# Stacked graph layers with layer normalisation over a dense 5120-node adjacency

A Trainium2 kernel in raw Bass, and a series of changes to it. Each change is traced through the code, then its result is given.

The kernel runs one stream per engine and orders them only by semaphores. SP loads the adjacency in seven column groups; in each group PE turns ten units chunk by chunk through four `turned` banks, ACT copies the chunks into the three slots of `staged`, PE multiplies from there, and SP stores the turned copy to `adj_t`. Each group also builds `t_acc`, which ACT copies (`copy_t`), PE turns (`turn_t`) and ACT places in `t_cur` (`take_t`). Afterwards a planned step loop makes five passes over `adj_t`, accumulating rows in open PSUM banks. Rows of passes 0 and 3 are normalised and multiplied by weights: pass 0 goes through two `weigh_bank` banks in two batches, which DVE and ACT read in opposite bank order, handing over by `mult_read` and `weigh_saved`.

## The inputs

The reference program's inputs, by name, type and shape:

~~~text
x: float32 [5120, 64]
adj: float32 [5120, 5120]
L0_gnn_W_u: float32 [64, 64]
L0_gnn_diag_u: float32 [2048]
L0_gnn_par_u: float32 [2]
L0_gnn_W_i: float32 [64, 64]
L0_gnn_diag_i: float32 [3072]
L0_gnn_par_i: float32 [2]
L0_gnn_ln_gamma: float32 [64]
L0_gnn_ln_beta: float32 [64]
L2_gnn_weights: float32 [4, 64, 64]
L2_gnn_bias: float32 [64]
L3_gnn_W: float32 [64, 64]
L3_gnn_b: float32 [64]
~~~

## The kernel

This version passes the check below. Parts that the changes do not touch are left out, as marked.

~~~python
import concourse.bass as bass
from concourse import mybir
from contextlib import ExitStack
import numpy as np
F32 = mybir.dt.float32
ALU = mybir.AluOpType
ACT = mybir.ActivationFunctionType
AX = mybir.AxisListType
P = 128
N = 5120
D = 64
U = 2048
B = 512
SUB = B // P
NB = N // B
NT = N // P
ROWS = NB // 2
CH = 2 * SUB
PAIR = 2 * B
COLS = NT // 2
PER_ROW = CH // 2
CHUNKS = 6
GW = CHUNKS * P
NG = -(-N // GW)
CHUNKS_LAST = NT - (NG - 1) * CHUNKS
TURN_BANKS = 4
TURN_EARLY = {3: 0, 5: 1, 8: 2}
SUMS_AHEAD = 4
X_PARTS = [(0, 2), (2, 5), (5, 10)]
PASSES = 5
STAGED = 3
EARLY_SLOTS = 1
LATE_SLOTS = 4
SLOTS = EARLY_SLOTS + NB + LATE_SLOTS
OPEN_BANKS = 5
EPS = 1e-5
UNIT_WORDS = CHUNKS // 2 * PAIR
TILE_WORDS = 2 * PAIR
class Chain:
    def __init__(self, eng, sem):
        self.eng, self.sem, self.n = eng, sem, 0
    def step(self, ins):
        ins.then_inc(self.sem, 1)
        self.n += 1
        self.eng.wait_ge(self.sem, self.n)
LAG = [7, 7, 7, 12]
NORM, MAKE, WEIGH = 3, 4, 5
READY = [9, 3, 3, 8, None]
WEIGHED = (0, 3)
# ... lines 50 to 133 left out
    def used_no(self, n):
        return self.dual_no.get(n, self.own_no[n])
    def row_at(self, step, delay, *passes):
        r = self.ended.get(step - delay)
        return [] if r is None or self.rows[r][0] not in passes else [r]
def gnn_stack(nc, x_d, adj_d, wu_d, du_d, pu_d, wi_d, di_d, pi_d, gam_d, bet_d, w2_d, b2_d, w3_d, b3_d, out_d):
    plan = Plan()
    ctx = ExitStack()
    with ctx:
        def sb(name, shape, dt=F32, stack=ctx):
            return stack.enter_context(nc.sbuf_tensor(name, shape, dt))
        def sem(name):
            return ctx.enter_context(nc.semaphore(name))
        adj_t = nc.dram_tensor("adj_t", (ROWS, P, NT * PAIR), F32, kind="Internal").ap()
        staged = sb("staged", [P, STAGED * UNIT_WORDS])
        X = sb("X", [P, NT, D])
        E = sb("E", [P, NT, D])
# ... lines 151 to 178 left out
        S = [cen[1][:, i * SUB:(i + 1) * SUB, :] for i in range(2)]
# ... lines 180 to 182 left out
        R = sb("R", [P, NT, D])
# ... lines 184 to 191 left out
        turned = [ctx.enter_context(nc.psum_tensor(f"turned{i}", [P, B], F32)) for i in range(TURN_BANKS)]
        acc = [ctx.enter_context(nc.psum_tensor(f"acc{i}", [P, B], F32)) for i in range(2)]
        t_acc = ctx.enter_context(nc.psum_tensor("t_acc", [P, B], F32))
        t_rows = ctx.enter_context(nc.psum_tensor("t_rows", [P, B], F32))
# ... lines 196 to 238 left out
        y_read = sem("y_read")
        rows_ready = sem("rows_ready")
        source_ready = sem("source_ready")
        feat_turned = sem("feat_turned")
        feat_copied = sem("feat_copied")
        feat_mult = sem("feat_mult")
        mult_read = sem("mult_read")
        weigh_saved = sem("weigh_saved")
        x_ready = sem("x_ready")
        deg_ready = sem("deg_ready")
        dis_ready = sem("dis_ready")
        out_ready = sem("out_ready")
        out_stored = [sem(f"out_stored{i}") for i in range(2)]
        dve_step = sem("dve_step")
        pool_step = sem("pool_step")
        adj_v = adj_d.rearrange("(m a p) k -> p m a k", a=SUB, p=P)
        x_v = x_d.rearrange("(t p) d -> p t d", p=P)
        out_v = out_d.rearrange("(m a p) d -> p m a d", a=CH, p=P)
        FEATURES = [R, E, C2, C1, R]
        UNITS = 2 * ROWS
        END_V = 2 * ROWS + 6
        LN_START = [("start", m) for m in range(NB)]
        LN_H = []
        for v in range(END_V + 1):
            if v % 2 == 1 and 0 <= v - 3 < 2 * ROWS:
                LN_H.append(("h", (v - 3) // 2))
            if v % 2 == 1 and 0 <= v - 7 < 2 * ROWS:
                LN_H.append(("x", (v - 7) // 2))
        LN_PASS = [(p, m) for p, m in plan.rows if p in WEIGHED]
        LN_NO = {x: i for i, x in enumerate(LN_START + LN_H + LN_PASS)}
        CENTRED_NO = {x: i for i, x in enumerate([x for x in LN_START + LN_H + LN_PASS if x[0] != "h"])}
        Y_READ_NO = {}
        for r, (p, m) in enumerate(plan.rows):
            if p != 2:
                Y_READ_NO[r] = len(Y_READ_NO) + 1
        def features_no(p, m):
            return m + 1 if p == 0 else ROWS + plan.row_no[p - 1, m] + 1
        def mult_no(r, batch=0):
            q = plan.weigh_no[r]
            return 2 * q + batch + 1 if q < ROWS else ROWS + q + 1
        def read_no(r, batch=0, half=0):
            q = plan.weigh_no[r]
            return 4 * q + 2 * batch + half + 1 if q < ROWS else 3 * ROWS + q + 1
        def slot(n):
            return n % SLOTS
        def chunks(g):
            return CHUNKS_LAST if g == NG - 1 else CHUNKS
        def chunk_no(g, u, i):
            return g * (UNITS * CHUNKS) + u * chunks(g) + i
        def unit_no(g, u):
            return g * UNITS + u
        def raw_of(g, m):
            return raw_last[:, m] if g == NG - 1 else raw[:, m]
        def staged_of(g, u):
            i = unit_no(g, u) % STAGED
            return staged[:, i * UNIT_WORDS:i * UNIT_WORDS + chunks(g) * B]
        def stored_by(g, u):
            return stored[unit_no(g, u) % STAGED], 16 * (unit_no(g, u) // STAGED + 1)
        SUMS = [(0, m) for m in range(SUMS_AHEAD)]
        for g in range(NG):
            for u in range(UNITS):
                if g == 0 and SUMS_AHEAD + u < NB:
                    SUMS.append((0, SUMS_AHEAD + u))
# ... lines 302 to 305 left out
        SUM_NO = {x: i + 1 for i, x in enumerate(SUMS)}
        def of(m):
            return slice(m * SUB, (m + 1) * SUB)
        def of_pair(m):
            return slice(m * CH, (m + 1) * CH)
        def over_features(v, n=CH):
            return v.unsqueeze(2).broadcast_to([P, n, D])
        def over_nodes(v, n=CH):
            return v[:, :].unsqueeze(1).broadcast_to([P, n, D])
        def every_other(v, batch, odd):
            return v[:, batch * SUB:(batch + 1) * SUB, :].rearrange("p (i e) d -> p i e d", e=2)[:, :, odd, :]
        def weigh_view(odd):
            return weigh_bank[odd][:, :].rearrange("p (i w d) -> p i w d", i=2, w=4)
        ego_turning = [acc[0][:, 0:SUB * D], t_rows[:, 0:SUB * D]]
        ego_product = acc[1][:, 0:SUB * D].rearrange("p (a d) -> p a d", d=D)
        N_STEPS = plan.steps
        TOTAL_UNITS = NG * UNITS
        block = ctx.enter_context(nc.Block())
        @block.sync
        def _(sp):
            def load_x(i):
                t = slice(X_PARTS[i][0] * SUB, X_PARTS[i][1] * SUB)
                sp.dma_start(X[:, t, :], x_v[:, t, :]).then_inc(x_in[i], 16)
            def load_first(m):
                sp.dma_start(raw[:, m], adj_v[:, m, :, 0:GW]).then_inc(raw_in[m], 16)
            load_x(0)
            sp.dma_start(diag_rows[0:U // P, :], du_d.rearrange("(t p) -> t p", p=P)).then_inc(diag_in, 16)
            sp.dma_start(diag_rows[U // P:NT, :], di_d.rearrange("(t p) -> t p", p=P)).then_inc(diag_in, 16)
            load_x(1)
            load_first(0)
# ... lines 336 to 338 left out
            def store(g, u):
                sp.wait_ge(chunk_copied, chunk_no(g, u, chunks(g)))
                at = (g * CHUNKS + u % 2 * (chunks(g) // 2)) * PAIR
                sp.dma_start(adj_t[u // 2, :, at:at + chunks(g) * B], staged_of(g, u)).then_inc(stored_by(g, u)[0], 16)
            def load_next(g, m):
                sp.wait_ge(chunk_turned, chunk_no(g, m // 2 * 2 + 1, chunks(g)))
                sp.wait_ge(deg_summed, SUM_NO[g, m])
                src = adj_v[:, m, :, (g + 1) * GW:(g + 1) * GW + chunks(g + 1) * P]
                sp.dma_start(raw_of(g + 1, m), src).then_inc(raw_in[m], 16)
            def load_turned(n):
                p, m, k, dual = plan.tiles[n]
                sp.dma_start(whole[slot(n)], adj_t[m, :, k * TILE_WORDS:(k + 1) * TILE_WORDS]).then_inc(whole_in[slot(n)], 16)
            def first_load(n):
                p, m, k, dual = plan.tiles[n]
                g = (2 * k + 1) // CHUNKS
                for u in (2 * m, 2 * m + 1):
                    sp.wait_ge(*stored_by(g, u))
                load_turned(n)
# ... lines 357 to 381 left out
        def _(pe):
            def multiply(v, t, tile, count, bank, start, stop):
                for c in range(count):
                    for h in range(2):
                        last = nc.tensor.matmul(bank[h * D:(h + 1) * D, :], v[:, t + c, :],
                                                tile[:, (2 * c + h) * B:(2 * c + h + 1) * B],
                                                start=start and c == 0, stop=stop and c == count - 1)
                return last
            def products_for_t(g, m):
                pe.wait_ge(raw_in[m], g * 16 + 16)
                columns = chunks(g) * P // 2
                for a in range(SUB):
                    for h in range(2):
                        last = nc.tensor.matmul(t_acc[h * D:(h + 1) * D, 0:columns], E[:, m * SUB + a, :],
                                                raw_of(g, m)[:, a, h * columns:(h + 1) * columns],
                                                start=(m == 0 and a == 0), stop=(m == NB - 1 and a == SUB - 1))
                if m == NB - 1:
                    last.then_inc(t_done, 1)
            def turn_unit(g, u, some):
                for i in some:
                    q = chunk_no(g, u, i)
                    if q >= TURN_BANKS:
                        pe.wait_ge(chunk_copied, q - (TURN_BANKS - 1))
                    c, h = u % 2 * (chunks(g) // 2) + i // 2, i % 2
                    for a in range(SUB):
                        b, sub = divmod(2 * a + h, SUB)
                        last = nc.tensor.transpose(turned[q % TURN_BANKS][:, a * P:(a + 1) * P],
                                                   raw_of(g, u // 2 * 2 + b)[:, sub, c * P:(c + 1) * P], ident[:, :])
                    last.then_inc(chunk_turned, 1)
            pe.wait_ge(made, 3)
            pe.wait_ge(diag_in, 16 * 2)
            nc.tensor.transpose(t_rows[:, 0:NT], diag_rows, ident[0:NT, 0:NT]).then_inc(diag_turned, 1)
            for m in range(NB + 2):
                if m < NB:
                    pe.wait_ge(ego_ready, m + 1)
                    if m >= 2:
                        pe.wait_ge(ego_copied, m - 1)
                    if m == 1:
                        pe.wait_ge(diag_ready, 1)
                    for i in range(2):
                        last = nc.tensor.transpose(ego_turning[m % 2][:, i * P:(i + 1) * P],
                                                   S[m % 2][:, 2 * i:2 * i + 2, :].rearrange("p a d -> p (a d)"), ident[:, :])
                    last.then_inc(ego_turned, 1)
                if 1 <= m <= NB:
                    r = m - 1
                    if r == 0:
                        pe.wait_ge(early_in, 16 * 6)
                    pe.wait_ge(ego_copied, r + 1)
                    if r >= 1:
                        pe.wait_ge(e_ready, r)
                    for i in range(2):
                        last = nc.tensor.matmul(ego_product[:, 2 * i:2 * i + 2, :], ego_t[r % 2][:, i * P:(i + 1) * P],
                                                w_in[:, 0 if r * B < U else 1, :], start=True, stop=True)
                    last.then_inc(ego_mult, 1)
                if m >= 2:
# ... lines 437 to 440 left out
            def turn_t(g):
                pe.wait_ge(t_copied, g + 1)
                for b in range(chunks(g) // 2):
                    last = nc.tensor.transpose(t_rows[:, b * P:(b + 1) * P], t_t[:, b * P:(b + 1) * P], ident[:, :])
                last.then_inc(t_turned, 1)
            def end_of_layer(v):
                m = (v - 2) // 2
                if v % 2 == 0 and 0 <= m < ROWS:
                    pe.wait_ge(h_added, (NG - 1) * ROWS + m + 1)
                    if m >= 2:
                        pe.wait_ge(squared, LN_NO["h", m - 2] + 1)
                    for a in range(SUB):
                        last = nc.tensor.matmul(aux[m % 2][:, a * P:(a + 1) * P], h_acc[:, m, a * P:(a + 1) * P],
                                                centring[:, :], start=True, stop=True)
                    last.then_inc(h_rows, 1)
                if v == 2 * ROWS + 2:
                    pe.wait_ge(squared, LN_NO["h", ROWS - 1] + 1)
            def group(g):
                for u in range(UNITS):
                    following = (g, u + 1) if u + 1 < UNITS else (g + 1, 0)
                    turns = following[0] < NG and following not in [(0, early) for early in TURN_EARLY.values()]
                    if u == 0 and g > 0:
                        products_for_t(g, NB - 1)
                    if turns:
                        turn_unit(*following, range(TURN_BANKS))
                    if u == 0:
                        turn_t(g)
                    if turns:
                        turn_unit(*following, range(TURN_BANKS, chunks(following[0])))
                    if u == 0:
                        pe.wait_ge(t_ready, g + 1)
                    pe.wait_ge(chunk_copied, chunk_no(g, u, chunks(g)))
                    pair = g * ROWS + u // 2
                    if u % 2 == 0 and pair >= 2:
                        pe.wait_ge(h_added, pair - 1)
                    multiply(t_cur, u % 2 * (chunks(g) // 2), staged_of(g, u), chunks(g) // 2, acc[pair % 2],
                             u % 2 == 0, u % 2 == 1).then_inc(used, 1)
                    if g + 1 < NG and u >= 1:
                        products_for_t(g + 1, u - 1)
                    if g + 1 == NG:
                        end_of_layer(u)
# ... lines 482 to 484 left out
            def open_wait(group):
                before = plan.bank_before[group]
                if before and before[0] == "own":
                    pe.wait_ge(y_saved, plan.row_no[before[1:]] + 1)
                elif before:
                    pe.wait_ge(part_saved, plan.part_no[before[1:]] + 1)
            for s in range(N_STEPS):
                if UNITS + s <= END_V:
                    end_of_layer(UNITS + s)
                n = plan.step_tile[s]
                if n is not None:
                    p, m, k, dual = plan.tiles[n]
                    pe.wait_ge(whole_in[slot(n)], 16 * (n // SLOTS + 1))
                    pe.wait_ge(rows_ready, features_no(p, k // PER_ROW))
                    first, last_one = plan.first_own[p, m] == n, plan.last_own[p, m] == n
                    if first:
# ... lines 501 to 503 left out
                for r in plan.row_at(s, 1, *range(PASSES)):
                    pe.wait_ge(y_saved, r + 1)
                    if r >= 1:
                        p, m = plan.rows[r - 1]
                        if p == 2:
                            pe.wait_ge(rows_ready, features_no(3, m))
                        else:
                            pe.wait_ge(y_read, Y_READ_NO[r - 1])
                    for a in range(SUB):
                        last = nc.tensor.transpose(y_rows_bank[:, a * P:(a + 1) * P], y_sb[r % 2][:, a * P:(a + 1) * P],
                                                   ident[:, :])
                    last.then_inc(y_rows, 1)
                for r in plan.row_at(s, WEIGH, *WEIGHED):
                    q = plan.weigh_no[r]
                    pe.wait_ge(source_ready, q + 1)
                    if q >= 1:
                        pe.wait_ge(mult_read, read_no(r) - 1)
                        pe.wait_ge(weigh_saved, 4 * min(q, ROWS))
                    for i in range(SUB):
                        last = nc.tensor.transpose(feat_bank[:, i * P:(i + 1) * P],
                                                   cen[r % 2][:, 2 * i:2 * i + 2, :].rearrange("p a d -> p (a d)"), ident[:, :])
                    last.then_inc(feat_turned, 1)
                for batch in range(2):
                    for r in plan.row_at(s, WEIGH + 1 + batch, 0):
                        q = plan.weigh_no[r]
                        pe.wait_ge(feat_copied, q + 1)
                        if q == 0:
                            pe.wait_ge(weights_ready, 1)
                        if batch == 1:
                            pe.wait_ge(mult_read, read_no(r, 0, 1))
                            pe.wait_ge(weigh_saved, read_no(r, 0, 1))
                        for i in range(2):
                            for odd in range(2):
                                rows = slice(odd * D, (odd + 1) * D)
                                nodes = slice((2 * batch + i) * P, (2 * batch + i + 1) * P)
                                last = nc.tensor.matmul(weigh_bank[odd][:, i * 4 * D:(i + 1) * 4 * D], feat_t[rows, nodes],
                                                        w0123[rows, :, :].rearrange("p w d -> p (w d)"), start=True, stop=True)
                        last.then_inc(feat_mult, 1)
                for r in plan.row_at(s, WEIGH + 1, 3):
                    pe.wait_ge(feat_copied, plan.weigh_no[r] + 1)
                    for i in range(SUB):
                        last = nc.tensor.matmul(weighed[:, 2 * i:2 * i + 2, :], feat_t[:, i * P:(i + 1) * P], w3[:, :],
                                                start=True, stop=True)
                    last.then_inc(feat_mult, 1)
                for n in plan.duals_in.get(s, []):
                    p, m, k, _ = plan.tiles[n]
                    row = (p + 1, m)
                    pe.wait_ge(rows_ready, features_no(p + 1, k // PER_ROW))
                    first, last_one = plan.first_dual[row] == n, plan.last_dual[row] == n
                    if first:
# ... lines 554 to 557 left out
        def _(act):
            def square(row, v, out):
                if row[0] == "h":
                    act.wait_ge(h_rows, row[1] + 1)
                else:
                    act.wait_ge(centred, CENTRED_NO[row] + 1)
                nc.scalar.activation(out, v, ACT.Square).then_inc(squared, 1)
            def copy_ego(m):
                act.wait_ge(ego_turned, m + 1)
                if m >= 2:
                    act.wait_ge(ego_mult, m - 1)
                nc.scalar.activation(ego_t[m % 2], ego_turning[m % 2], ACT.Copy).then_inc(ego_copied, 1)
            def copy_unit(g, u, some):
                for i in some:
                    q = chunk_no(g, u, i)
                    act.wait_ge(chunk_turned, q + 1)
                    if i == 0 and unit_no(g, u) >= STAGED:
                        sem_before, count = stored_by(g, u)
                        act.wait_ge(sem_before, count - 16)
                        act.wait_ge(used, unit_no(g, u) - STAGED + 1)
                    nc.scalar.activation(staged_of(g, u)[:, i * B:(i + 1) * B], turned[q % TURN_BANKS][:, :], ACT.Copy) \
                        .then_inc(chunk_copied, 1)
            for i, src in ((0, pu_d), (2, pi_d)):
                act.dma_start(par[:, i:i + 2], src.partition_broadcast(P)).then_inc(early_in, 16)
            act.wait_ge(made, 2)
            for i, src in ((0, wu_d), (1, wi_d)):
                for h in range(2):
                    act.dma_start(w_in[h * D:(h + 1) * D, i, h * D:(h + 1) * D], src).then_inc(early_in, 16)
            act.wait_ge(diag_turned, 1)
            nc.scalar.activation(diag[:, :], t_rows[:, 0:NT], ACT.Copy).then_inc(diag_ready, 1)
            for m in range(NB + 2):
                if m < NB:
                    square(("start", m), R0[:, of(m), :], sq[m % 2][:, 0:SUB, :])
                if m >= 2:
                    copy_ego(m - 2)
                if m - 2 in TURN_EARLY:
                    copy_unit(0, TURN_EARLY[m - 2], range(CHUNKS))
            w0123_v = w2_d.rearrange("k i o -> i k o")
            for dst, src in ((w3[0:D, 0:D], w3_d), (w3[D:2 * D, D:2 * D], w3_d),
                             (w0123[0:D, :, :], w0123_v), (w0123[D:2 * D, :, :], w0123_v),
                             (gam[:, :], gam_d.partition_broadcast(P)), (bet[:, :], bet_d.partition_broadcast(P)),
                             (b2[:, :], b2_d.partition_broadcast(P)), (b3[:, :], b3_d.partition_broadcast(P))):
                act.dma_start(dst, src).then_inc(late_in, 16)
            def copy_t(g):
                act.wait_ge(t_done, g + 1)
                if g > 0:
                    act.wait_ge(t_turned, g)
                columns = chunks(g) * P // 2
                nc.scalar.activation(t_t[:, 0:columns], t_acc[:, 0:columns], ACT.Copy).then_inc(t_copied, 1)
            def take_t(g):
                act.wait_ge(t_turned, g + 1)
                if g > 0:
                    act.wait_ge(used, g * UNITS)
                half = chunks(g) // 2
                nc.scalar.activation(t_cur[:, 0:2 * half, :].rearrange("p (h b) d -> p b h d", h=2),
                                     t_rows[:, 0:half * P].rearrange("p (b h d) -> p b h d", b=half, h=2), ACT.Copy) \
                    .then_inc(t_ready, 1)
            def end_of_layer(v):
                m = (v - 2) // 2
                if v % 2 == 0 and 0 <= m < ROWS:
                    act.wait_ge(h_rows, m + 1)
                    nc.scalar.activation(E[:, of_pair(m), :], aux_rows[m % 2], ACT.Copy)
                    if m >= 2:
                        act.wait_ge(var_ready, LN_NO["h", m - 2] + 1)
                    square(("h", m), aux_rows[m % 2], sq[m % 2][:, :, :])
                m = (v - 6) // 2
                if v % 2 == 0 and 0 <= m < ROWS:
                    if m >= 2:
                        act.wait_ge(var_ready, LN_NO["x", m - 2] + 1)
                    square(("x", m), E[:, of_pair(m), :], cen[m % 2][:, :, :])
            def group(g):
                for u in range(UNITS):
                    following = (g, u + 1) if u + 1 < UNITS else (g + 1, 0)
                    turns = following[0] < NG and following not in [(0, early) for early in TURN_EARLY.values()]
                    if u == 0:
                        copy_t(g)
                    if turns:
                        copy_unit(*following, range(TURN_BANKS))
                    if u == 0:
                        take_t(g)
                    if turns:
                        copy_unit(*following, range(TURN_BANKS, chunks(following[0])))
                    if g + 1 == NG:
                        end_of_layer(u)
            for g in range(NG):
                group(g)
            for s in range(N_STEPS):
                if UNITS + s <= END_V:
                    end_of_layer(UNITS + s)
                for p, m in plan.parts_in.get(s, []):
                    act.wait_ge(multiplied, plan.dual_no[plan.last_dual[p, m]])
                    act.wait_ge(y_saved, plan.row_no[p - 1, m] + 1)
                    nc.scalar.activation(part[:, m, :], open_bank[plan.bank["dual", p, m]], ACT.Copy).then_inc(part_saved, 1)
                for r in plan.row_at(s, NORM, *WEIGHED):
                    square(plan.rows[r], cen[r % 2][:, :, :], sq[r % 2][:, :, :])
                for r in plan.row_at(s, WEIGH, *WEIGHED):
                    q = plan.weigh_no[r]
                    act.wait_ge(feat_turned, q + 1)
                    if q >= 1:
                        act.wait_ge(feat_mult, mult_no(r) - 1)
                    nc.scalar.activation(feat_t[:, :], feat_bank[:, :], ACT.Copy).then_inc(feat_copied, 1)
                for batch in range(2):
                    for r in plan.row_at(s, WEIGH + 1 + batch, 0):
                        p, m = plan.rows[r]
                        act.wait_ge(feat_mult, mult_no(r, batch))
                        for half, odd in enumerate((1, 0)):
                            if half == 1:
                                act.wait_ge(mult_read, read_no(r, batch, 0))
                            rows = C12[:, :, m * CH + batch * SUB:m * CH + (batch + 1) * SUB, :] \
                                .rearrange("p w (i e) d -> p w i e d", e=2)
                            nc.scalar.activation(rows[:, :, :, odd, :],
                                                 weigh_view(odd)[:, :, 1:3, :].rearrange("p i w d -> p w i d"), ACT.Copy) \
                                .then_inc(weigh_saved, 1)
                for r in plan.row_at(s, 4, 4):
                    p, m = plan.rows[r]
                    act.wait_ge(out_ready, m + 1)
                    act.dma_start(out_v[:, m], out_rows[m % 2][:, :, :]).then_inc(out_stored[m % 2], 16)
            for i in range(2):
                act.wait_ge(out_stored[i], 16 * len(range(i, ROWS, 2)))
        @block.vector
        def _(dve):
            chain = Chain(dve, dve_step)
            stt = nc.vector.scalar_tensor_tensor
            def centre(row, v, t, out):
                n = t.stop - t.start
                chain.step(nc.vector.tensor_reduce(total[:, t], v, AX.X, ALU.add))
                stt(out, over_features(total[:, t], n), -1.0 / D, v, ALU.mult, ALU.add).then_inc(centred, 1)
            def variance(row, squares, t):
                dve.wait_ge(squared, LN_NO[row] + 1)
                chain.step(nc.vector.tensor_reduce(rstd[:, t], squares, AX.X, ALU.add))
                nc.vector.tensor_scalar(rstd[:, t], rstd[:, t], 1.0 / D, EPS, ALU.mult, ALU.add).then_inc(var_ready, 1)
            def relu_norm(row, c, t, out):
                dve.wait_ge(pow_ready, LN_NO[row] + 1)
                return stt(out, c, 0.0, over_features(rstd[:, t], t.stop - t.start), ALU.max, ALU.mult)
            def sum_rows(g, m):
                dve.wait_ge(raw_in[m], g * 16 + 16)
                nc.vector.tensor_reduce(deg_part[:, of(m), g], raw_of(g, m), AX.X, ALU.add).then_inc(deg_summed, 1)
            for i in range(NB + 4):
                for j, (first, _) in enumerate(X_PARTS):
                    if i == first:
                        dve.wait_ge(x_in[j], 16)
# ... lines 699 to 702 left out
                if 0 <= i - 2 < NB:
                    m = i - 2
                    chain.step(relu_norm(("start", m), R0[:, of(m), :], of(m), R0[:, of(m), :]))
                    if m == 0:
                        dve.wait_ge(early_in, 16 * 6)
                        chain.step(nc.vector.tensor_tensor(par[:, 0:1], par[:, 0:1], par[:, 1:2], ALU.mult))
                        chain.step(nc.vector.tensor_tensor(par[:, 2:3], par[:, 2:3], par[:, 3:4], ALU.mult))
                        dve.wait_ge(diag_ready, 1)
                    if m >= 2:
                        dve.wait_ge(ego_turned, m - 1)
                    nc.vector.tensor_tensor(S[m % 2], R0[:, of(m), :], over_features(diag[:, of(m)], SUB),
                                            ALU.mult).then_inc(ego_ready, 1)
                if 0 <= i - 4 < NB:
                    m = i - 4
                    dve.wait_ge(ego_mult, m + 1)
                    stt(E[:, of(m), :], ego_product, par[:, 0:1] if m * B < U else par[:, 2:3], R0[:, of(m), :],
                        ALU.mult, ALU.add).then_inc(e_ready, 1)
            for m in range(SUMS_AHEAD):
                sum_rows(0, m)
            def add_h(g, m):
                pair = g * ROWS + m
                dve.wait_ge(used, 2 * pair + 2)
                if g == 0:
                    if m == 0:
                        dve.wait_ge(res_added, 1)
                    ins = nc.vector.tensor_copy(h_acc[:, m, :], acc[pair % 2][:, :])
                else:
                    if m == 0:
                        dve.wait_ge(h_added, g * ROWS)
                    ins = nc.vector.tensor_tensor(h_acc[:, m, :], acc[pair % 2][:, :], h_acc[:, m, :], ALU.add)
                ins.then_inc(h_added, 1)
            def end_of_layer(v):
                m = (v - 3) // 2
# ... lines 736 to 745 left out
                if v % 2 == 0 and 0 <= m < ROWS:
                    relu_norm(("x", m), E[:, of_pair(m), :], of_pair(m), R[:, of_pair(m), :]).then_inc(rows_ready, 1)
            def group(g):
                for u in range(UNITS):
                    if u % 2 == 1:
                        add_h(g, u // 2)
                    if g == 0 and SUMS_AHEAD + u < NB:
                        sum_rows(0, SUMS_AHEAD + u)
                    if g > 0 and u == 0:
                        sum_rows(g, NB - 1)
                    if g + 1 < NG and u >= 1:
                        sum_rows(g + 1, u - 1)
                    if g + 1 == NG:
                        end_of_layer(u)
# ... lines 760 to 763 left out
            dve.wait_ge(deg_summed, NG * NB)
            nc.vector.tensor_reduce(dis[:, :], deg_part[:, :, :], AX.X, ALU.add).then_inc(deg_ready, 1)
            for s in range(N_STEPS):
                if UNITS + s <= END_V:
                    end_of_layer(UNITS + s)
                for batch in (1, 0):
                    for r in plan.row_at(s, WEIGH + 1 + batch, 0):
                        p, m = plan.rows[r]
                        dve.wait_ge(feat_mult, mult_no(r, batch))
                        e, x = E[:, of_pair(m), :], X[:, of_pair(m), :]
                        for half, odd in enumerate((0, 1)):
                            if half == 1:
                                dve.wait_ge(weigh_saved, read_no(r, batch, 0))
                            ins = nc.vector.tensor_copy(every_other(e, batch, odd), weigh_view(odd)[:, :, 3, :])
                            if (batch, half) == (1, 1):
                                ins.then_inc(rows_ready, 1)
                            v = every_other(x, batch, odd)
                            nc.vector.tensor_tensor(v, weigh_view(odd)[:, :, 0, :], v, ALU.add).then_inc(mult_read, 1)
                        dve.wait_ge(mult_read, read_no(r, batch, 1))
                for r in plan.row_at(s, WEIGH + 1, 3):
                    p, m = plan.rows[r]
                    dve.wait_ge(feat_mult, mult_no(r))
                    f = R[:, of_pair(m), :]
                    nc.vector.tensor_tensor(f, weighed, over_nodes(b3), ALU.add).then_inc(mult_read, 1)
                    dve.wait_ge(mult_read, read_no(r))
                    dve.wait_ge(dis_ready, 1)
                    nc.vector.tensor_tensor(f, f, over_features(dis[:, of_pair(m)]), ALU.mult).then_inc(rows_ready, 1)
                for r in plan.row_at(s, MAKE, *WEIGHED):
                    p, m = plan.rows[r]
                    relu_norm((p, m), cen[r % 2][:, :, :], of_pair(m), cen[r % 2][:, :, :]).then_inc(source_ready, 1)
                    if p == 0:
                        x = X[:, of_pair(m), :]
                        chain.step(nc.vector.tensor_tensor(x, x, over_nodes(b2), ALU.add))
                for r in plan.row_at(s, NORM, *WEIGHED):
                    variance(plan.rows[r], sq[r % 2][:, :, :], of_pair(plan.rows[r][1]))
                for r in plan.row_at(s, 2, *range(PASSES)):
                    p, m = plan.rows[r]
                    x = X[:, of_pair(m), :]
                    dve.wait_ge(y_rows, r + 1)
                    if p in WEIGHED:
                        nc.vector.tensor_tensor(x, y_node, x, ALU.add).then_inc(y_read, 1)
                        dve.wait_ge(y_read, Y_READ_NO[r])
                        centre((p, m), x, of_pair(m), cen[r % 2][:, :, :])
                    elif p == 1:
                        c = C2[:, of_pair(m), :]
                        dve.wait_ge(weigh_saved, 4 * ROWS)
                        stt(c, y_node, 2.0, c, ALU.mult, ALU.add).then_inc(rows_ready, 1)
                        stt(x, y_node, -2.0, x, ALU.mult, ALU.add).then_inc(y_read, 1)
                        dve.wait_ge(y_read, Y_READ_NO[r])
                    elif p == 2:
                        c = C1[:, of_pair(m), :]
                        stt(c, y_node, 2.0, c, ALU.mult, ALU.add).then_inc(rows_ready, 1)
                    else:
                        o = cen[r % 2][:, :, :]
                        nc.vector.tensor_tensor(o, y_node, R[:, of_pair(m), :], ALU.add).then_inc(y_read, 1)
                        dve.wait_ge(y_read, Y_READ_NO[r])
                        chain.step(stt(o, o, 0.0, over_features(dis[:, of_pair(m)]), ALU.max, ALU.mult))
                        if m >= 2:
                            dve.wait_ge(out_stored[m % 2], 16 * (m // 2))
                        nc.vector.tensor_tensor(out_rows[m % 2][:, :, :], o, x, ALU.add).then_inc(out_ready, 1)
                for r in plan.row_at(s, 1, *range(PASSES)):
                    p, m = plan.rows[r]
                    dve.wait_ge(multiplied, plan.own_no[plan.last_own[p, m]])
                    if r >= 2:
                        dve.wait_ge(y_rows, r - 1)
                    bank = open_bank[plan.bank["own", p, m]]
                    if (p, m) in plan.part_no:
                        dve.wait_ge(part_saved, plan.part_no[p, m] + 1)
                        ins = nc.vector.tensor_tensor(y_sb[r % 2], bank, part[:, m, :], ALU.add)
                    else:
                        ins = nc.vector.tensor_copy(y_sb[r % 2], bank)
                    ins.then_inc(y_saved, 1)
        @block.gpsimd
        def _(pool):
# ... lines 838 to 848 left out
            pool.wait_ge(made, 2)
            op.tensor_tensor(centring[:, :], centring[:, :], ident[:, :], ALU.add).then_inc(made, 1)
            def raise_variances(rows, t):
                for row in rows:
                    pool.wait_ge(var_ready, LN_NO[row] + 1)
                    v = rstd[:, t(row[1])]
                    op.tensor_tensor(v, v, minus_half[:, t(0)], ALU.pow).then_inc(pow_ready, 1)
            raise_variances(LN_START, of)
            pool.wait_ge(e_ready, NB)
            op.tensor_tensor(X[:, :, :], X[:, :, :], R0, ALU.add).then_inc(res_added, 1)
            pool.wait_ge(res_added, 1)
            pool.wait_ge(late_in, 16 * 8)
            chain.step(op.tensor_tensor(X[:, :, :], X[:, :, :], bet[:, :].unsqueeze(1).broadcast_to([P, NT, D]), ALU.add))
            op.tensor_tensor(w0123[:, 0:2, :], w0123[:, 0:2, :], w0123[:, 2:4, :], ALU.subtract).then_inc(weights_ready, 1)
            for row in LN_H:
                raise_variances([row], of_pair)
                if row[0] == "h":
# ... lines 866 to 869 left out
                    chain.step(op.tensor_tensor(e, e, over_nodes(gam), ALU.mult))
                    op.tensor_tensor(x, x, e, ALU.add).then_inc(x_ready, 1)
            pool.wait_ge(deg_ready, 1)
            chain.step(op.tensor_scalar(dis[:, :], dis[:, :], 1.0, None, ALU.add))
# ... lines 874 to 876 left out
            chain.step(op.tensor_scalar(diag[:, :], diag[:, :], -1.0, 1.0, ALU.mult, ALU.add))
            op.tensor_tensor(dis[:, :], dis[:, :], diag[:, :], ALU.mult).then_inc(dis_ready, 1)
            raise_variances(LN_PASS, of_pair)
_INS = ['x', 'adj', 'L0_gnn_W_u', 'L0_gnn_diag_u', 'L0_gnn_par_u', 'L0_gnn_W_i', 'L0_gnn_diag_i', 'L0_gnn_par_i',
        'L0_gnn_ln_gamma', 'L0_gnn_ln_beta', 'L2_gnn_weights', 'L2_gnn_bias', 'L3_gnn_W', 'L3_gnn_b']
def kernel(**inputs):
# ... lines 883 to 888 left out
    for name in _INS:
        a = _np.ascontiguousarray(inputs[name])
        arrays[f"in_{name}_dram"] = a
        args.append(nc.dram_tensor(f"in_{name}_dram", a.shape, _mybir.dt.from_np(a.dtype), kind="ExternalInput").ap())
    out = nc.dram_tensor("out_dram", (N, D), _mybir.dt.float32, kind="ExternalOutput").ap()
# ... lines 894 to 897 left out
~~~

## The check

Each version is built for the chip and then run in the instruction-level simulator with its race detector on. The run must end, and the outputs must be finite and agree with the reference within bounds. A version can fail by a data race (a PSUM bank conflict among them), a semaphore race, a deadlock, NaN or inf, wrong values, a read of memory that it has not written, or a refusal by the build. The simulator fills memory that was never written with NaN and refuses most reads of bytes that still belong to an earlier tile.

## Change 1, to the kernel above

~~~diff
--- before.py
+++ after.py
@@ -517,8 +517,8 @@
                     q = plan.weigh_no[r]
                     pe.wait_ge(source_ready, q + 1)
                     if q >= 1:
-                        pe.wait_ge(mult_read, read_no(r) - 1)
-                        pe.wait_ge(weigh_saved, 4 * min(q, ROWS))
+                        pe.wait_ge(mult_read, mult_no(r) - 1)
+                        pe.wait_ge(weigh_saved, 2 * min(q, ROWS))
                     for i in range(SUB):
                         last = nc.tensor.transpose(feat_bank[:, i * P:(i + 1) * P],
                                                    cen[r % 2][:, 2 * i:2 * i + 2, :].rearrange("p a d -> p (a d)"), ident[:, :])
~~~

In PE's step loop, the waits ahead of the `feat_bank` transposes change from `read_no(r) - 1` to `mult_no(r) - 1` on `mult_read` and from `4 * min(q, ROWS)` to `2 * min(q, ROWS)` on `weigh_saved`. Three things are to be checked: whether every DVE read of an earlier row's `weigh_bank` precedes the next row's matmuls into it, whether every ACT read of it does too, and whether both engines' reads of `weigh_bank[1]`, which lies in `t_rows` like `feat_bank`, precede the `feat_bank` transposes.

A pass 0 row raises `mult_read` four times and `weigh_saved` four times, so at q = 1 the new counts, 2 and 2, cover batch 0 only. PE still stands at `pe.wait_ge(source_ready, q + 1)`, raised by DVE's `MAKE` line at the row's end + 4. The removed wait for 4q stood at end + 5, while the matmuls behind those reads are issued at the previous row's end + 7; the kernel above ends, so such rows end at least three steps apart. DVE's batch loop stands ahead of the `MAKE` line in a step, so `dve.wait_ge(mult_read, read_no(r, batch, 1))`, value 4q, comes before the next `MAKE`. Pass 3 rows are two or more apart by the same reasoning, and their read at end + 6 also precedes `MAKE`. DVE's reads are ordered.

The matmuls wait at `pe.wait_ge(feat_copied, q + 1)`. ACT issues that `feat_t` copy at end + 5, at least one step behind the previous row's last save. The Trainium skill's page "PSUM — Partial Sum Buffer" calls ScalarE's queue strict FIFO with increments on completion, so all 4q saves precede the matmuls.

Verdict: it passes the check.

Result: the version passed the check.

## Change 2, to the kernel above

~~~diff
--- before.py
+++ after.py
@@ -256,6 +256,7 @@
         out_v = out_d.rearrange("(m a p) d -> p m a d", a=CH, p=P)
         FEATURES = [R, E, C2, C1, R]
         UNITS = 2 * ROWS
+        AHEAD = 2
         END_V = 2 * ROWS + 6
         LN_START = [("start", m) for m in range(NB)]
         LN_H = []
@@ -457,7 +458,7 @@
                     pe.wait_ge(squared, LN_NO["h", ROWS - 1] + 1)
             def group(g):
                 for u in range(UNITS):
-                    following = (g, u + 1) if u + 1 < UNITS else (g + 1, 0)
+                    following = (g, u + AHEAD) if u + AHEAD < UNITS else (g + 1, u + AHEAD - UNITS)
                     turns = following[0] < NG and following not in [(0, early) for early in TURN_EARLY.values()]
                     if u == 0 and g > 0:
                         products_for_t(g, NB - 1)
~~~

PE's `group` now turns the unit `AHEAD = 2` places after the current one instead of the next one, while ACT's `group` is left as it is. Two things are to be checked: whether every `chunk_copied` count that `turn_unit` awaits is reachable by ACT without a `t_done` that PE signals later, and whether `raw_in` has been awaited for each `raw` block before `turn_unit` reads it.

`turn_unit` waits for `chunk_copied` of `q - (TURN_BANKS - 1)`. PE now turns unit (1, 1), chunks 66 to 71, at group 0, `u = 9`. Chunks 66 to 69 need counts 63 to 66. ACT copies unit (1, 0), chunks 60 to 65, at its own `u = 9`, which brings the count to exactly 66. Chunk 70 needs 67.

ACT's next copy is chunk 66, at group 1, `u = 0`, but `copy_t(g)` stands first there with `act.wait_ge(t_done, g + 1)`, value 2. The second `t_done` comes from `products_for_t(1, 9)`, which PE issues under `if u == 0 and g > 0` in group 1. That line is behind PE's wait for 67, and the 67th copy is behind ACT's wait for `t_done`. Neither can move.

As for `raw_in`, units (1, 0) and (1, 1) read blocks 0 and 1. `products_for_t(1, 0)` and `products_for_t(1, 1)` waited for 32 on those semaphores at `u = 1` and `u = 2`, ahead of the turns at `u = 8` and `u = 9`. Those reads are covered; the circle between PE and ACT stops the kernel.

Verdict: it deadlocks.

Result: the version deadlocked.

~~~text
DeadlockException: Deadlock detected!
simulate(): machine quiescent with 55 timeline(s) still parked — deadlock:
  core 0 I-120: parked on SemWait { wait: SyncWait { sync_type: semaphore, id: 138, ant_name: Some("chunk_turned"), wait_mode: sem_ge_imm, wait_value: Some(72), wait_reg: None }, receive_overhead_ns: 0 }
  core 0 I-1701: parked on DeviceAcquire { device: Engine { engine: PE, component: WAIT_STAGE }, role: OTHER, parts: DeviceParts { mask: 65535, mode: 0 } }
  core 0 I-1701: parked on SemWait { wait: SyncWait { sync_type: semaphore, id: 139, ant_name: Some("chunk_copied"), wait_mode: sem_ge_imm, wait_value: Some(67), wait_reg: None }, receive_overhead_ns: 29 }
  core 0 I-1702: parked on DeviceAcquire { device: Engine { engine: PE, component: WAIT_STAGE }, role: OTHER, parts: DeviceParts { mask: 65535, mode: 0 } }
[cut]
~~~

## Change 3, on top of change 1

~~~diff
--- before.py
+++ after.py
@@ -530,8 +530,8 @@
                         if q == 0:
                             pe.wait_ge(weights_ready, 1)
                         if batch == 1:
-                            pe.wait_ge(mult_read, read_no(r, 0, 1))
-                            pe.wait_ge(weigh_saved, read_no(r, 0, 1))
+                            pe.wait_ge(mult_read, mult_no(r))
+                            pe.wait_ge(weigh_saved, 2 * q + 1)
                         for i in range(2):
                             for odd in range(2):
                                 rows = slice(odd * D, (odd + 1) * D)
~~~

Before the second batch of pass 0's weight matmuls, PE's waits change from `read_no(r, 0, 1)` on both semaphores to `mult_no(r)` on `mult_read` and `2 * q + 1` on `weigh_saved`. Two things are to be checked: whether DVE has read batch 0 from both `weigh_bank` banks before batch 1 overwrites them, and whether ACT has saved batch 0 from both banks by then.

Take the first weighed row, q = 0. DVE reads batch 0 in the order `enumerate((0, 1))`: `weigh_bank[0]` raises `mult_read` to 1, `weigh_bank[1]` to 2. PE's new wait is `mult_no(r)`, which is 1, so it is met while DVE's read of `weigh_bank[1]` is still to come. That bank is unprotected.

ACT goes the other way, `enumerate((1, 0))`: saving `weigh_bank[1]` raises `weigh_saved` to 1, and saving `weigh_bank[0]`, after `act.wait_ge(mult_read, read_no(r, batch, 0))`, raises it to 2. PE waits for `2 * q + 1`, again 1. The same `mult_read` of 1 therefore releases ACT's read of `weigh_bank[0]` and PE's batch 1.

Batch 1's first matmul has `i` = 0 and `odd` = 0, so it writes `weigh_bank[0]` while ACT may be reading it. This clash is met before the one on `weigh_bank[1]`, because the `odd` loop writes bank 0 first. The Trainium skill's page "PSUM — Partial Sum Buffer" lists a TensorE write beside a ScalarE read of one bank and quadrant as a collision error, so the chip reports it too.

Verdict: it fails with a data race.

Result: the version failed with a data race.

~~~text
PsumBankConflict: PSUM bank conflict (core 0): PE WRITE(turned3) and the earlier Activation READ(turned3) both use PSUM bank 3, partitions 0-31, and nothing orders them: the earlier instruction is Activation instruction #468 and engine PE is only synchronized with Activation instructions through #467. Two engines may not access one 2048-byte PSUM bank within the same 32-partition quadrant at the same time, reads included and whether or not their bytes overlap (here partitions 0-127 on Activation and 0-127 on PE): the bank is one single-ported RAM per partition and the hardware does not arbitrate. On trn2 the NEFF runs to completion and NRT reports TRAINIUM_NC_ERROR_TYPE_PSUM_COLLISION (NRT_EXEC_COMPLETED_WITH_ERR, code 1004), a colliding read can return corrupted data and a colliding Activation or DVE write is mostly dropped; measured for every pairing of a PE write, an Activation read or write and a DVE read or write in one block, clean across quadrants and across banks. Order the two with a semaphore wait, or put them on different banks. (neuron-cc's scheduler fences such pairs, in a pass concourse does not run; Tile serializes the accesses to each PSUM bank.)
[cut]
~~~

## Change 4, to the kernel above

~~~diff
--- before.py
+++ after.py
@@ -256,6 +256,7 @@
         out_v = out_d.rearrange("(m a p) d -> p m a d", a=CH, p=P)
         FEATURES = [R, E, C2, C1, R]
         UNITS = 2 * ROWS
+        AHEAD = 2
         END_V = 2 * ROWS + 6
         LN_START = [("start", m) for m in range(NB)]
         LN_H = []
@@ -457,7 +458,7 @@
                     pe.wait_ge(squared, LN_NO["h", ROWS - 1] + 1)
             def group(g):
                 for u in range(UNITS):
-                    following = (g, u + 1) if u + 1 < UNITS else (g + 1, 0)
+                    following = (g, u + AHEAD) if u + AHEAD < UNITS else (g + 1, u + AHEAD - UNITS)
                     turns = following[0] < NG and following not in [(0, early) for early in TURN_EARLY.values()]
                     if u == 0 and g > 0:
                         products_for_t(g, NB - 1)
@@ -627,7 +628,7 @@
                     square(("x", m), E[:, of_pair(m), :], cen[m % 2][:, :, :])
             def group(g):
                 for u in range(UNITS):
-                    following = (g, u + 1) if u + 1 < UNITS else (g + 1, 0)
+                    following = (g, u + AHEAD) if u + AHEAD < UNITS else (g + 1, u + AHEAD - UNITS)
                     turns = following[0] < NG and following not in [(0, early) for early in TURN_EARLY.values()]
                     if u == 0:
                         copy_t(g)
~~~

The `group` functions of PE and ACT both now turn and copy the unit `AHEAD = 2` places after the current one instead of the next one. Two things are to be checked: whether each of the `STAGED` slots of `staged` has been used and stored before `copy_unit` refills it, and whether the waits of `turn_unit`, `copy_unit`, `turn_t` and `copy_t` can all be met across group boundaries.

Let n be the `unit_no` of the current trip. PE and ACT both handle unit n + 2, whose slot in `staged` last held n - 1. At `i == 0` `copy_unit` waits for `used` of (n + 2) - 3 + 1 = n, and PE has multiplied units 0 to n - 1 before it turns n + 2, so that count needs nothing ahead. It also waits for the store of n - 1, which `store` issues on that unit's own `chunk_copied` count. The coming multiply of n reads a different slot, n mod 3. Three slots suffice.

At group 0, `u = 9`, both engines handle (1, 1), chunks 66 to 71, and neither meets `turn_t` or `copy_t` in that trip: ACT's copy of chunk 66 gives PE its 67, and PE's turns give ACT 71 and 72. At group 1, `u = 0`, PE first issues `products_for_t(1, 9)`, so `t_done` reaches 2 and `copy_t(1)` raises `t_copied` to 2. Chunks 72 to 75 need copies up to 72, already made; ACT copies them with `used` at 10. `turn_t(1)` then proceeds, and `take_t(1)` finds `used` of 10. Later boundaries have the same order.

Verdict: it passes the check.

Result: the version passed the check.

## Change 5, to the kernel above

~~~diff
--- before.py
+++ after.py
@@ -416,8 +416,6 @@
                     pe.wait_ge(ego_ready, m + 1)
                     if m >= 2:
                         pe.wait_ge(ego_copied, m - 1)
-                    if m == 1:
-                        pe.wait_ge(diag_ready, 1)
                     for i in range(2):
                         last = nc.tensor.transpose(ego_turning[m % 2][:, i * P:(i + 1) * P],
                                                    S[m % 2][:, 2 * i:2 * i + 2, :].rearrange("p a d -> p (a d)"), ident[:, :])
~~~

PE no longer waits for `diag_ready` at `m == 1`, ahead of the transposes of `S[1]` into `ego_turning[1]`, which lies in `t_rows`. Two things are to be checked: whether ACT's copy of `t_rows` into `diag` is complete before those transposes write the bank, and whether `ego_ready` can reach the awaited count only after DVE has itself waited for `diag_ready`.

`ego_turning` lies in `acc[0]` for even `m` and in `t_rows[:, 0:SUB * D]` for odd `m`, so `m == 1` is the first trip that writes the `t_rows` bank after the diagonal was turned into its first 40 columns. ACT reads those columns in `nc.scalar.activation(diag[:, :], t_rows[:, 0:NT], ACT.Copy).then_inc(diag_ready, 1)`; the increment sits on the reading instruction, so it fires when the read is complete. PE's remaining gate at that trip is `pe.wait_ge(ego_ready, m + 1)`, value 2. The bank is safe exactly if that count implies `diag_ready` of 1.

`ego_ready` rises once per `S` product on DVE. Under `if m == 0:` DVE stands at `dve.wait_ge(diag_ready, 1)` ahead of the first product, because the product reads `diag`. Count 1 already implies the completed copy, and the second product lies behind the same wait in DVE's stream. The chain from ACT through DVE to PE therefore orders the read before the transposes of `S[1]`. For `m` = 3 and above, `pe.wait_ge(ego_copied, m - 1)` guards the bank as it stands.

Verdict: it passes the check.

Result: the version passed the check.

## Change 6, on top of change 1

~~~diff
--- before.py
+++ after.py
@@ -276,9 +276,6 @@
         def mult_no(r, batch=0):
             q = plan.weigh_no[r]
             return 2 * q + batch + 1 if q < ROWS else ROWS + q + 1
-        def read_no(r, batch=0, half=0):
-            q = plan.weigh_no[r]
-            return 4 * q + 2 * batch + half + 1 if q < ROWS else 3 * ROWS + q + 1
         def slot(n):
             return n % SLOTS
         def chunks(g):
@@ -530,8 +527,8 @@
                         if q == 0:
                             pe.wait_ge(weights_ready, 1)
                         if batch == 1:
-                            pe.wait_ge(mult_read, read_no(r, 0, 1))
-                            pe.wait_ge(weigh_saved, read_no(r, 0, 1))
+                            pe.wait_ge(mult_read, mult_no(r))
+                            pe.wait_ge(weigh_saved, 2 * q + 1)
                         for i in range(2):
                             for odd in range(2):
                                 rows = slice(odd * D, (odd + 1) * D)
@@ -660,14 +657,12 @@
                     for r in plan.row_at(s, WEIGH + 1 + batch, 0):
                         p, m = plan.rows[r]
                         act.wait_ge(feat_mult, mult_no(r, batch))
-                        for half, odd in enumerate((1, 0)):
-                            if half == 1:
-                                act.wait_ge(mult_read, read_no(r, batch, 0))
+                        for odd in range(2):
                             rows = C12[:, :, m * CH + batch * SUB:m * CH + (batch + 1) * SUB, :] \
                                 .rearrange("p w (i e) d -> p w i e d", e=2)
-                            nc.scalar.activation(rows[:, :, :, odd, :],
-                                                 weigh_view(odd)[:, :, 1:3, :].rearrange("p i w d -> p w i d"), ACT.Copy) \
-                                .then_inc(weigh_saved, 1)
+                            ins = nc.scalar.activation(rows[:, :, :, odd, :],
+                                                       weigh_view(odd)[:, :, 1:3, :].rearrange("p i w d -> p w i d"), ACT.Copy)
+                        ins.then_inc(weigh_saved, 1)
                 for r in plan.row_at(s, 4, 4):
                     p, m = plan.rows[r]
                     act.wait_ge(out_ready, m + 1)
@@ -771,21 +766,21 @@
                         p, m = plan.rows[r]
                         dve.wait_ge(feat_mult, mult_no(r, batch))
                         e, x = E[:, of_pair(m), :], X[:, of_pair(m), :]
-                        for half, odd in enumerate((0, 1)):
-                            if half == 1:
-                                dve.wait_ge(weigh_saved, read_no(r, batch, 0))
-                            ins = nc.vector.tensor_copy(every_other(e, batch, odd), weigh_view(odd)[:, :, 3, :])
-                            if (batch, half) == (1, 1):
-                                ins.then_inc(rows_ready, 1)
-                            v = every_other(x, batch, odd)
-                            nc.vector.tensor_tensor(v, weigh_view(odd)[:, :, 0, :], v, ALU.add).then_inc(mult_read, 1)
-                        dve.wait_ge(mult_read, read_no(r, batch, 1))
+                        nc.vector.tensor_copy(every_other(e, batch, 0), weigh_view(0)[:, :, 3, :])
+                        ins = nc.vector.tensor_copy(every_other(e, batch, 1), weigh_view(1)[:, :, 3, :])
+                        if batch == 1:
+                            ins.then_inc(rows_ready, 1)
+                        v = every_other(x, batch, 0)
+                        nc.vector.tensor_tensor(v, weigh_view(0)[:, :, 0, :], v, ALU.add)
+                        v = every_other(x, batch, 1)
+                        nc.vector.tensor_tensor(v, weigh_view(1)[:, :, 0, :], v, ALU.add).then_inc(mult_read, 1)
+                        dve.wait_ge(mult_read, mult_no(r, batch))
                 for r in plan.row_at(s, WEIGH + 1, 3):
                     p, m = plan.rows[r]
                     dve.wait_ge(feat_mult, mult_no(r))
                     f = R[:, of_pair(m), :]
                     nc.vector.tensor_tensor(f, weighed, over_nodes(b3), ALU.add).then_inc(mult_read, 1)
-                    dve.wait_ge(mult_read, read_no(r))
+                    dve.wait_ge(mult_read, mult_no(r))
                     dve.wait_ge(dis_ready, 1)
                     nc.vector.tensor_tensor(f, f, over_features(dis[:, of_pair(m)]), ALU.mult).then_inc(rows_ready, 1)
                 for r in plan.row_at(s, MAKE, *WEIGHED):
@@ -806,7 +801,7 @@
                         centre((p, m), x, of_pair(m), cen[r % 2][:, :, :])
                     elif p == 1:
                         c = C2[:, of_pair(m), :]
-                        dve.wait_ge(weigh_saved, 4 * ROWS)
+                        dve.wait_ge(weigh_saved, 2 * ROWS)
                         stt(c, y_node, 2.0, c, ALU.mult, ALU.add).then_inc(rows_ready, 1)
                         stt(x, y_node, -2.0, x, ALU.mult, ALU.add).then_inc(y_read, 1)
                         dve.wait_ge(y_read, Y_READ_NO[r])
~~~

The waits between the two halves of a batch are removed, ACT and DVE each signal once per batch, `read_no` is deleted, and the remaining waits use per-batch counts. Two things are to be checked: whether ACT and DVE are kept from reading the same `weigh_bank` bank at once, and whether every `mult_read` and `weigh_saved` threshold matches the new increments.

Row 0, batch 0: ACT waits for `feat_mult` of 1 and then runs `for odd in range(2)`, so its first activation reads `weigh_view(0)`. DVE waits for the same `feat_mult` of 1 and reads `weigh_view(0)` in its first `tensor_copy` and again in `nc.vector.tensor_tensor(v, weigh_view(0)[:, :, 0, :], v, ALU.add)`. In the version it starts from the engines took opposite banks and exchanged `mult_read` and `weigh_saved` between halves; both those waits are gone, and each of the two semaphores now rises only on its engine's last read of the batch.

Nothing now keeps the two out of `weigh_bank[0]` together. The Trainium skill's page "PSUM — Partial Sum Buffer" counts a ScalarE read with a VectorE read of one bank and quadrant as a collision, disjoint columns included, with wrong data returned; both engines read all 128 partitions.

The counts themselves agree. Each batch adds one to each semaphore, so batch `b` of row q ends `mult_read` at 2q + b + 1, which is `mult_no`. PE's `2 * q + 1` is batch 0's save, and DVE's `2 * ROWS` is all ten. The thresholds hold, but the bank is read by two engines unordered.

Verdict: it fails with a data race.

Result: the version failed with a data race.

~~~text
PsumBankConflict: PSUM bank conflict (core 0): Activation READ(turned3) and the earlier DVE READ(turned3) both use PSUM bank 3, partitions 0-31, and nothing orders them: the earlier instruction is DVE instruction #224 and engine Activation is only synchronized with DVE instructions through #220. Two engines may not access one 2048-byte PSUM bank within the same 32-partition quadrant at the same time, reads included and whether or not their bytes overlap (here partitions 0-127 on DVE and 0-127 on Activation): the bank is one single-ported RAM per partition and the hardware does not arbitrate. On trn2 the NEFF runs to completion and NRT reports TRAINIUM_NC_ERROR_TYPE_PSUM_COLLISION (NRT_EXEC_COMPLETED_WITH_ERR, code 1004), a colliding read can return corrupted data and a colliding Activation or DVE write is mostly dropped; measured for every pairing of a PE write, an Activation read or write and a DVE read or write in one block, clean across quadrants and across banks. Order the two with a semaphore wait, or put them on different banks. (neuron-cc's scheduler fences such pairs, in a pass concourse does not run; Tile serializes the accesses to each PSUM bank.)
[cut]
~~~
